# A change to a kernel

A Trainium2 kernel in raw Bass. Each change is traced through the code before it is run; then its result is given, and at the end why.

## The inputs

From the reference program:

~~~python
kernel_name = 'mk_cond_resid_d2_seqx_r2_fb6e60'
~~~

The reference program's inputs, by name, type and shape:

~~~text
x: float32 [8, 512, 512]
cond_1024: float32 [8, 512]
L0_cond_Wx: float32 [512, 2048]
L0_cond_Wh: float32 [512, 2048]
L0_cond_b: float32 [2048]
L1_cond_conv_b: float32 [512]
L1_cond_Wp: float32 [512, 128]
L1_cond_bp: float32 [128]
L1_cond_Ws: float32 [512, 64]
L1_cond_bs: float32 [64]
L1_cond_A_log: float32 [64]
L1_cond_dt_log: float32 [64]
L1_cond_Wo: float32 [64, 512]
L1_cond_bo: float32 [512]
~~~

## The kernel

This version passes the check below. Parts that the changes do not touch are left out, as marked.

~~~python
import concourse.bass as bass
from concourse import mybir
from contextlib import ExitStack
def lstm_ssm_kernel(nc: bass.Bass, x, cond, Wx, Wh, b, conv_b, Wp, bp, Ws, bs, A_log, dt_log, Wo, bo, out):
    f32 = mybir.dt.float32
    f32r = mybir.dt.float32r
    f16 = mybir.dt.float16
    bf16 = mybir.dt.bfloat16
    i32 = mybir.dt.int32
    ALU = mybir.AluOpType
    ACT = mybir.ActivationFunctionType
    NB, T, D, H, G, N = 8, 512, 512, 512, 4, 64
    KC = D // 128
    TB = 32
    NBLK = T // TB
    COLS = NB * TB
    TAPS = 8
    HALO = (TAPS - 1) * NB
    ROW = HALO + COLS
    TT = TB // 2
    NG = T // TT
    SC = 4096.0
    XR = 4
    HS = 4
    SERIES = 7
    ctx = ExitStack()
    with ctx:
        def sb(name, shape, dt=f32):
            return ctx.enter_context(nc.sbuf_tensor(name, shape, dt))
        def bank(name):
            return ctx.enter_context(nc.psum_tensor(name, [128, 512], f32))
        def sem(name):
            return ctx.enter_context(nc.semaphore(name))
# ... lines 34 to 38 left out
        xh = sb("xh", [128, 2, KC, 128], f32r)
        xl = sb("xl", [128, 2, KC, 128], f32r)
        xs = sb("xs", [128, KC, 512])
        seed = sb("seed", [128, 2, TT // 2, 2, 256])
        mask = sb("mask", [128, 2])
        yt = sb("yt", [128, XR, KC, ROW])
        h32 = sb("h32", [128, KC, HS, NB])
# ... lines 46 to 48 left out
        cvot = sb("cvot", [128, 2048])
        xn = sb("xn", [128, 2, D])
        wp = sb("wp", [128, KC, 2 * N])
        ws = sb("ws", [128, KC, N])
        woa = sb("woa", [N + 1, D])
        vec = sb("vec", [52, 128])
        vecT = sb("vecT", [128, 52])
        sml = sb("sml", [5, N])
        smT = sb("smT", [N, 5])
        smC = sb("smC", [128, 2])
# ... lines 59 to 61 left out
        top = sb("top", [128, 8])
# ... lines 63 to 79 left out
        dec = sb("dec", [N, TB])
        dtv = sb("dtv", [N, 2])
        decay = sb("decay", [N, 1])
        cv = cvot[:, 0:KC * COLS].rearrange("p (c n) -> p c n", c=KC)
        ot = cvot[:, KC * COLS:2048].rearrange("p (i d) -> p i d", i=2)
        scratch = nc.dram_tensor("xw_rows", [2, KC, 128, 512], f32, kind="Internal").ap()
        rec = [bank("recA"), bank("recB")]
# ... lines 87 to 89 left out
        pbc = bank("pbc")
# ... lines 91 to 93 left out
        s_late = sem("s_late")
        s_wx = [sem(f"s_wx{g}") for g in range(G)]
        s_wh = [sem(f"s_wh{k}") for k in range(KC)]
        s_bias = sem("s_bias")
        s_rows = [sem(f"s_rows{c}") for c in range(KC)]
        s_seedin = sem("s_seedin")
        s_out = [sem(f"s_out{i}") for i in range(2)]
        s_zero, s_ident = sem("s_zero"), sem("s_ident")
        s_os = [sem(f"s_os{q}") for q in range(2)]
        s_h32 = [sem(f"s_h32{q}") for q in range(2)]
        s_rec = [sem(f"s_rec{q}") for q in range(2)]
        s_xtr, s_xmm = sem("s_xtr"), sem("s_xmm")
        s_umm, s_bcmm, s_omm = sem("s_umm"), sem("s_bcmm"), sem("s_omm")
        s_vt, s_st, s_bits, s_top = sem("s_vt"), sem("s_st"), sem("s_bits"), sem("s_top")
        s_tr = [sem(f"s_tr{q}") for q in range(2)]
        s_add = [sem(f"s_add{q}") for q in range(2)]
# ... lines 110 to 112 left out
        s_h = [sem(f"s_h{q}") for q in range(2)]
        s_max, s_scale, s_wlo, s_first, s_bl, s_hz, s_mask = (
            sem(n) for n in ("s_max", "s_scale", "s_wlo", "s_first", "s_bl", "s_hz", "s_mask"))
        s_yadd, s_halo, s_conv = sem("s_yadd"), sem("s_halo"), sem("s_conv")
        s_wxh, s_wxl, s_xlow = sem("s_wxh"), sem("s_wxl"), sem("s_xlow")
        s_vecT, s_smT, s_ones, s_dec = (sem(n) for n in ("s_vecT", "s_smT", "s_ones", "s_dec"))
        s_den, s_rcp, s_w, s_w2, s_ser, s_sp = (sem(n) for n in ("s_den", "s_rcp", "s_w", "s_w2", "s_ser", "s_sp"))
# ... lines 120 to 122 left out
        s_seed = [sem(f"s_seed{q}") for q in range(2)]
        s_whi = sem("s_whi")
        s_xev, s_wev, s_oev = sem("s_xev"), sem("s_wev"), sem("s_oev")
        s_abs, s_pos, s_ssig, s_ct, s_usb = (sem(n) for n in ("s_abs", "s_pos", "s_ssig", "s_ct", "s_usb"))
        convb_col = lambda c: vecT[:, 16 + c:17 + c]
        cond_col = lambda k, c: vecT[:, 20 + 4 * k + c:21 + 4 * k + c]
        wxv = Wx.rearrange("(k p) (g c n) -> p k g c n", p=128, g=G, c=KC)
        whv = Wh.rearrange("(k p) n -> p k n", p=128)
        wxm = [[w[:, :, :].rearrange("p k (g c j u) -> p k c j g u", g=G, c=KC, j=4) for w in (wxh, wxl)]][0]
        bm = bhl[:, :].rearrange("p (g c j u) -> p c j g u", g=G, c=KC, j=4)
        wst = seed[:, :, :, :, :].rearrange("p s t q f -> p (s t q f)").rearrange("p (k n) -> p k n", k=KC)
        def steps_of(a, m, i):
            return a[:, TB * m + TT * i:TB * m + TT * i + TT, :]
        def stage(c):
            flat = cvot[:, :] if c % 2 else yt[:, 2:4, :, :].rearrange("p m k r -> p (m k r)")[:, 0:KC * H]
            return flat.rearrange("p (k g n) -> p k g n", k=KC, g=G)
        def due(t, first, rate, count):
            return range(max(0, (t - first) * rate), min(count, (t - first + 1) * rate))
        LAST = NBLK - 2
        pieces = [(n, 0, TB) for n in range(NBLK - 1)] + [(NBLK - 1, a, e) for a, e in ((0, 16), (16, 32))]
        NP = len(pieces)
        pieces_of = {n: [i for i, p in enumerate(pieces) if p[0] == n] for n in range(NBLK)}
        MANY = (5, 7, 12)
        EARLY = 8
        def span(i):
            n, a, e = pieces[i]
            return n, a, e, NB * (e - a)
        def parts_of(i):
            n, a, e, cols = span(i)
            down = list(range(TAPS - 1, -1, -1))
            return [(a, e, down)] if i < NP - 1 else [(a, e - 2 * HS, down), (e - 2 * HS, e, down[::-1])]
        def conv_order(i):
            groups = ((0, 1), (2, 3)) if i < LAST else (range(KC),)
            order = [(part, c, z) for part in range(len(parts_of(i))) for cs in groups for z in range(TAPS) for c in cs]
            if i == NP - 1:
                late = [(1, c, z) for cs in ((0, 1), (2, 3)) for z in range(TAPS // 2, TAPS) for c in cs]
                order[-len(late):] = late
            return order
        conv_count = {}
        for i in range(NP):
            for part, c, z in conv_order(i):
                conv_count[i, c, part, z] = len(conv_count) + 1
        def rcp_parts(key):
            return 1 if key < 2 or span(key - 2)[3] <= COLS // 2 else 4
        rcp_count = [sum(rcp_parts(f) for f in range(key + 1)) for key in range(NP + 2)]
        def soft_order(key):
            return ["abs", "pos", "sig"], ["den"] + ["rcp"] * rcp_parts(key) + ["w", "w2", "top"] + ["term"] * SERIES + ["sum"]
        def post_order(i):
            on_act, on_dve = soft_order(i + 2)
            return ["u"] + on_act + ["c"] + on_dve + ["drive"] + ["scan"] * NB + ["ys"]
        par_order = sum(soft_order(0), []) + ["dtv"] + sum(soft_order(1), []) + ["dtv", "decay"]
        PAR = (6, 3)
        conv_when, post_when, u_when, bc_when, out_when = {}, {}, {}, {}, {}
        begin = T - TB - 1
        for i, (n, a, e) in enumerate(pieces):
            if i < LAST:
                base = TB * n + TB
                conv_when[i] = [(0, KC * TAPS, base + 1, 2)]
                u_when[i] = [base + 10 + k for k in range(KC)]
                bc_when[i] = [base + z for z in (14, 15, 17, 18)]
                post_when[i] = (base + 19, 2)
                out_when[n, 0] = (base + 36, base + 37, base + 38)
                out_when[n, 1] = (base + 39, base + 41, base + 42)
                continue
            many = MANY[i - LAST]
            slot = max(begin + 1, TB * n + e)
            jobs = len(conv_order(i))
            conv_when[i] = []
            rest = 0
            if i == NP - 1:
                slot = max(begin + 1, T - 2 * HS)
                conv_when[i].append((0, KC * TAPS, slot, EARLY))
                slot = max(slot + KC * TAPS // 8, T - HS)
                conv_when[i].append((KC * TAPS, 3 * KC * TAPS // 2, slot, EARLY))
                slot = max(slot + 2, T)
                rest = 3 * KC * TAPS // 2
            u_when[i] = [slot + 1] * KC
            conv_when[i].append((rest, jobs, slot, many))
            slot += (jobs - rest - 1) // many + 1
            gap = (2, 1, 0)[i - LAST]
            bc_when[i] = [slot + gap * k // 2 for k in range(KC)]
            begin = slot + 3 * gap // 2 + 1
            post_when[i] = (begin, many)
            slot = begin + (len(post_order(i)) - 1) // many + 2
            if i == LAST:
# ... lines 208 to 212 left out
        END = slot + 1
        def x_base(g):
            return TT * (g - 2) + 1
        def ev_when(g):
            return x_base(g) + KC - 1
        load_of = [0] * (END + 1)
        for i in range(NP):
            if i < LAST:
                for k in range(KC):
                    load_of[u_when[i][k]] += 2
                    load_of[bc_when[i][k]] += 2
        for (n, i), when in out_when.items():
            load_of[when[0]] += 2
            load_of[when[1]] += 2
# ... lines 227 to 240 left out
        def tiles_done(t):
            return sum(1 for j in range(quota[t][1]) if project[j][1:] == (KC - 1, 3))
        block = ctx.enter_context(nc.Block())
        @block.sync
        def _(sync):
            def load_x(g):
                if g >= 2:
                    sync.wait_ge(s_xtr, g - 1)
                sync.dma_start(xn[:, g % 2, :], steps_of(x, g // 2, g % 2)).then_inc(s_xn[g % 2], 16)
            def rows_out(g, c):
                sync.wait_ge(s_wev, KC * g + c + 1)
                sync.dma_start(scratch[g % 2, c, :, :], xs[:, c, :]).then_inc(s_rows[c], 16)
            def rows_back(g, c):
                if c == 0 and g >= 2:
                    sync.wait_ge(s_seed[1], TT * (g - 1))
                if c == 0 and g == 0:
                    sync.wait_ge(s_whi, KC)
                    sync.wait_ge(s_wlo, KC)
                sync.wait_ge(s_rows[c], 16 * (g + 1))
                back = scratch[g % 2, c, :, :].rearrange("(t q) (j f) -> j q t f", q=2 * NB, j=4)
                for j in range(4):
                    sync.dma_start(seed[32 * j:32 * j + 2 * NB, g % 2, :, c // 2, 128 * (c % 2):128 * (c % 2) + 128],
                                   back[j]).then_inc(s_seedin, 16)
            load_x(0)
            load_x(1)
            sync.dma_start(vec[0:16, :], b.rearrange("(r p) -> r p", p=128)).then_inc(s_par, 16)
# ... lines 267 to 273 left out
                sync.dma_start(xs[z:z + 1, :, :].rearrange("p c n -> p (c n)"),
                               b.rearrange("(a n) -> a n", a=1)).then_inc(s_bias, 16)
            for k in range(KC):
                sync.dma_start(wst[:, k, :], whv[:, k, :]).then_inc(s_wh[k], 16)
            for c in range(KC):
                if c >= 2:
                    sync.wait_ge(s_wxl, c - 1)
                for k in range(KC):
                    sync.dma_start(stage(c)[:, k, :, :], wxv[:, k, :, c, :]).then_inc(s_wx[c], 16)
            for c in range(KC):
                rows_out(0, c)
                if c:
                    rows_back(0, c - 1)
            rows_back(0, KC - 1)
            sync.dma_start(wp[:, :, :], Wp.rearrange("(k p) n -> p k n", p=128)).then_inc(s_late, 16)
            sync.dma_start(ws[:, :, :], Ws.rearrange("(k p) n -> p k n", p=128)).then_inc(s_late, 16)
            sync.dma_start(woa[0:N, :], Wo).then_inc(s_late, 16)
            sync.dma_start(woa[N:N + 1, :], bo.rearrange("(a n) -> a n", a=1)).then_inc(s_late, 16)
            sync.dma_start(smC[N:2 * N, 0:1], bp[N:2 * N].rearrange("(p a) -> p a", a=1)).then_inc(s_late, 16)
            sync.dma_start(smC[N:2 * N, 1:2], bs.rearrange("(p a) -> p a", a=1)).then_inc(s_late, 16)
            load_x(2)
            load_x(3)
            for t in range(END):
                if t % TT == TT // 2 and 4 <= t // TT + 3 < NG:
                    load_x(t // TT + 3)
                if t < T - TT:
                    for c in range(tiles_done(t - 1) if t % TT else 0, tiles_done(t)):
                        rows_out(t // TT + 1, c)
                        rows_back(t // TT + 1, c)
                for n in range(NBLK):
                    for i in range(2):
                        if out_when[n, i][2] == t:
# ... lines 306 to 311 left out
        def _(pool):
            pool.memset(ident[:, :], 0.0).then_inc(s_zero, 1)
            pool.wait_ge(s_zero, 1)
            pool.affine_select(out=ident[:, :], in_=ident[:, :], compare_op=ALU.not_equal, fill=1.0, base=0,
                               pattern=[[-1, 128]], channel_multiplier=1).then_inc(s_ident, 1)
            for t in range(T):
                pool.wait_ge(s_tg[0], t + 1)
                pool.tensor_scalar(osc[0][:, :], act[0][:, 2, :], 1.0, SC, ALU.add, ALU.mult).then_inc(s_os[0], 1)
                for q in range(2):
                    pool.wait_ge(s_tc[q], t + 1)
                    pool.wait_ge(s_os[q], t + 1)
                    if t % HS == 0 and t and q == 0:
                        pool.wait_ge(s_yadd, t // HS)
                    pool.tensor_tensor(h32[:, 2 * q:2 * q + 2, t % HS, :],
                                       osc[q][:, :].rearrange("p (c b) -> p c b", c=2),
                                       tc[q][:, :].rearrange("p (c b) -> p c b", c=2), ALU.mult).then_inc(s_h32[q], 1)
        @block.tensor
        def _(pe):
# ... lines 330 to 352 left out
            def recur(t, half, k):
                if half == 0 and k % 2 == 0:
                    pe.wait_ge(s_h[k // 2], t + 1)
                if k == 0:
                    pe.wait_ge(s_seed[half], t + 1)
                for h in (h0b if t == 0 else [hb[(t - 1) % 2]]):
                    for w in (whi, wlo):
                        for j in range(4):
                            ins = pe.matmul(rec[half][32 * j:32 * j + 2 * NB, 0:256].rearrange("p (c f) -> p c f", c=2),
                                            h[:, k, :],
                                            w[:, k, :, :].rearrange("p (c j) f -> p c j f", j=4)[:, 2 * half:2 * half + 2, j, :],
                                            start=False, stop=(k == KC - 1), skip_group_check=True)
                if k == KC - 1:
                    ins.then_inc(s_rec[half], 1)
            def y_u(i, k):
                n, a, e, cols = span(i)
                if k == 0:
                    pe.wait_ge(s_yadd, (TB * n + e - 1) // HS + 1)
                    if i:
                        pe.wait_ge(s_usb, i)
                for z in range(2):
                    some = slice(z * cols // 2, z * cols // 2 + cols // 2)
                    src = yt[:, n % XR, k, HALO + NB * a:HALO + NB * e]
                    ins = pe.matmul(pu[N * z:N * z + N, some], ws[:, k, :], src[:, some],
                                    start=(k == 0), stop=(k == KC - 1))
                if k == KC - 1:
                    ins.then_inc(s_umm, 1)
            def y_bc(i, k):
                n, a, e, cols = span(i)
                if k == 0 and i:
                    pe.wait_ge(s_ct, i)
                pe.wait_ge(s_conv, max(conv_count[i, k, p, TAPS - 1] for p in range(len(parts_of(i)))))
                ins = pe.matmul(pbc[:, 0:cols], wp[:, k, :], cv[:, k, 0:cols], start=(k == 0), stop=(k == KC - 1))
                if k == KC - 1:
                    ins.then_inc(s_bcmm, 1)
            def o_residual(n, i, c):
                if c == 0:
                    pe.wait_ge(s_yadd, (TB * n + TT * i + TT - 1) // HS + 1)
                    if (n, i) != (0, 0):
                        pe.wait_ge(s_oev, 2 * n + i)
                pe.matmul(po[:, 128 * c:128 * c + 128], yt[:, n % XR, c, HALO + 128 * i:HALO + 128 * i + 128],
                          ident[:, :], start=(c == 0), stop=False, is_transpose=True)
# ... lines 395 to 402 left out
            def beside(t):
                for i in range(NP):
                    for k in range(KC):
                        if u_when[i][k] == t:
                            y_u(i, k)
                    for k in range(KC):
                        if bc_when[i][k] == t:
                            y_bc(i, k)
                for n in range(NBLK):
                    for i in range(2):
                        if out_when[n, i][0] == t:
                            for c in range(KC):
                                o_residual(n, i, c)
                        for z in range(2):
                            if out_when[n, i][1 + z] == t:
                                o_matmul(n, i, z)
                for g in range(2, NG):
                    for k in range(KC):
                        if x_base(g) + k == t:
                            x_transpose(g, k)
                for c, k, part in project[slice(*quota[t])]:
                    x_project(t // TT + 1, c, k, part)
# ... lines 425 to 441 left out
            for t in range(END):
# ... lines 443 to 448 left out
                    recur(t, 1, 1)
                    recur(t, 1, 2)
                    recur(t, 1, 3)
                if t == TB:
                    pe.wait_ge(s_late, 16 * 6)
                beside(t)
        @block.scalar
        def _(act_eng):
# ... lines 457 to 473 left out
            def x_rows(g, c):
# ... lines 475 to 481 left out
                act_eng.activation(dst[:, :, 0:3, :], src[:, :, 0:3, :], ACT.Copy, scale=scale[:, 2:3])
                act_eng.activation(dst[:, :, 3, :], src[:, :, 3, :], ACT.Copy, scale=scale[:, 3:4]).then_inc(s_wev, 1)
            def seeds(t, q):
                if t % TT == 0 and q == 0:
                    act_eng.wait_ge(s_seedin, 256 * (t // TT + 1))
                act_eng.activation(rec[q][:, 0:256], seed[:, t // TT % 2, t % TT // 2, q, :],
                                   ACT.Copy, scale=mask[:, t % 2:t % 2 + 1]).then_inc(s_seed[q], 1)
            def soft(key, name, src, bias, cols):
                if name == "abs":
                    act_eng.activation(av[:, 0:cols], src, ACT.Abs, bias=bias).then_inc(s_abs, 1)
                elif name == "pos":
                    act_eng.activation(sp[:, 0:cols], src, ACT.Relu, bias=bias).then_inc(s_pos, 1)
                elif name == "sig":
                    act_eng.wait_ge(s_abs, key + 1)
                    act_eng.activation(sg[:, 0:cols], av[:, 0:cols], ACT.Sigmoid, scale=-1.0).then_inc(s_ssig, 1)
            def post(i, name):
                n, a, e, cols = span(i)
                half = cols // 2
                if name == "u":
                    act_eng.wait_ge(s_umm, i + 1)
                    if i:
                        act_eng.wait_ge(s_scan, i)
                    else:
                        act_eng.wait_ge(s_dtv, 2)
                        act_eng.wait_ge(s_late, 16 * 6)
                    act_eng.activation(us[:, 0:half], pu[0:N, 0:half], ACT.Identity, bias=smT[:, 2:3])
                    act_eng.activation(us[:, half:cols], pu[N:2 * N, half:cols], ACT.Identity,
                                       bias=smC[N:2 * N, 1:2]).then_inc(s_usb, 1)
                elif name == "c":
                    if i:
                        act_eng.wait_ge(s_ys, i)
                    act_eng.activation(ct[:, 0:cols], pbc[N:2 * N, 0:cols], ACT.Tanh,
                                       bias=smC[N:2 * N, 0:1]).then_inc(s_ct, 1)
                else:
                    if name == "abs":
                        act_eng.wait_ge(s_bcmm, i + 1)
                    soft(i + 2, name, pbc[0:N, 0:cols], smT[:, 0:1], cols)
            def param(j):
                key = 0 if j < par_order.index("dtv") else 1
                col = (4, 3)[key]
                if par_order[j] == "abs":
                    if key:
                        act_eng.wait_ge(s_dtv, 1)
                    else:
                        act_eng.wait_ge(s_smT, 1)
                soft(key, par_order[j], smT[:, col:col + 1], 0.0, 1)
# ... lines 528 to 532 left out
            def beside(t):
                for i in range(NP):
                    order = post_order(i)
                    for j in due(t, *post_when[i], len(order)):
                        post(i, order[j])
                for j in due(t, *PAR, len(par_order)):
                    param(j)
                for n in range(NBLK):
                    for i in range(2):
                        if out_when[n, i][2] == t:
                            o_store(n, i)
                for g in range(2, NG):
                    for part in range(2):
                        if ev_when(g) + part == t:
                            x_evacuate(g, part)
                for c, k, part in project[slice(*quota[t])]:
                    if part == 3:
                        x_rows(t // TT + 1, c)
            def gates(t, q):
                act_eng.wait_ge(s_add[q], t + 1)
                act_eng.activation(act[q][:, 0:G, :].rearrange("p g n -> p (g n)"),
                                   pre[q][:, :, :, :].rearrange("p g c b -> p (g c b)"), ACT.Tanh, scale=gain).then_inc(s_tg[q], 1)
            def opened(t):
                act_eng.wait_ge(s_tg[1], t + 1)
                act_eng.activation(osc[1][:, :], act[1][:, 2, :], ACT.Copy, bias=SC, scale=SC).then_inc(s_os[1], 1)
            def tanh_c(t, q):
                act_eng.wait_ge(s_c[q], t + 2)
                act_eng.activation(tc[q][:, :], act[q][:, 4, :], ACT.Tanh, scale=0.5).then_inc(s_tc[q], 1)
# ... lines 561 to 565 left out
            act_eng.reg_load(gain, scale[0:1, 1:2].bitcast(i32))
            for k in range(KC):
                dst = whi[:, k, :, :].rearrange("p c (g u) -> p g c u", g=G)
                src = wst[:, k, :].rearrange("p (g c u) -> p g c u", g=G, u=32)
                act_eng.activation(dst[:, 0:3, :, :], src[:, 0:3, :, :], ACT.Copy, scale=scale[:, 0:1])
                act_eng.activation(dst[:, 3, :, :], src[:, 3, :, :], ACT.Copy, scale=top[:, 7:8]).then_inc(s_whi, 1)
            for c in range(KC):
                x_rows(0, c)
# ... lines 574 to 590 left out
        def _(dve):
            def x_low(g, part):
                m, i = g // 2, g % 2
                if part == 0:
                    dve.wait_ge(s_xev, g + 1)
                    if g >= 2:
                        dve.wait_ge(s_xmm, KC * (g - 1))
                ks = slice(2 * part, 2 * part + 2)
                ins = dve.tensor_tensor(xl[:, g % 2, ks, :], yt[:, m % XR, ks, HALO + 128 * i:HALO + 128 * i + 128],
                                        xh[:, g % 2, ks, :].bitcast(f32), ALU.subtract)
                if part:
                    ins.then_inc(s_xlow, 1)
# ... lines 603 to 610 left out
            def w_low(k):
                dve.wait_ge(s_whi, k + 1)
                for g in range(G):
                    ins = dve.scalar_tensor_tensor(
                        wlo[:, k, :, :].rearrange("p c (g u) -> p g c u", g=G)[:, g, :, :],
                        wst[:, k, :].rearrange("p (g c u) -> p g c u", g=G, u=32)[:, g, :, :],
                        top[:, 7:8] if g == 3 else scale[:, 0:1],
                        whi[:, k, :, :].rearrange("p c (g u) -> p g c u", g=G)[:, g, :, :], ALU.mult, ALU.subtract)
                ins.then_inc(s_wlo, 1)
            def open_(t, q):
                dve.wait_ge(s_rec[q], t + 1)
                dve.transpose(tr[q][:, :, :, :, :].rearrange("p c g z b -> p (c g z b)"),
                              rec[q][:, 0:256]).then_inc(s_tr[q], 1)
# ... lines 624 to 653 left out
            def y_halo(n):
                if n == 0:
                    dve.memset(yt[:, 0, :, 0:HALO], 0.0).then_inc(s_halo, 1)
                    return
                dve.wait_ge(s_yadd, TB * n // HS)
                dve.tensor_copy(yt[:, n % XR, :, 0:HALO], yt[:, (n - 1) % XR, :, COLS:ROW]).then_inc(s_halo, 1)
            def conv(i, part, c, z):
                n, a, e, cols = span(i)
                lo, hi, taps = parts_of(i)[part]
                k = taps[z]
                cvv = cv[:, c, NB * (lo - a):NB * (hi - a)]
                src = yt[:, n % XR, c, NB * (lo + k):NB * (hi + k)]
                last = hi - 1 + k - (TAPS - 1)
                if last >= 0 and (z == 0 or part):
                    dve.wait_ge(s_yadd, (TB * n + last) // HS + 1)
                if z == 0:
                    dve.wait_ge(s_halo, n + 1)
                    if i:
                        dve.wait_ge(s_bcmm, i)
                    dve.tensor_scalar(cvv, src, cond_col(k, c), convb_col(c), ALU.mult, ALU.add).then_inc(s_conv, 1)
                else:
                    dve.wait_ge(s_conv, conv_count[i, c, part, z - 1])
                    dve.scalar_tensor_tensor(cvv, src, cond_col(k, c), cvv, ALU.mult, ALU.add).then_inc(s_conv, 1)
            def soft(key, name, z, cols):
                S = lambda a: a[:, 0:cols]
                if name == "den":
                    dve.wait_ge(s_ssig, key + 1)
                    dve.tensor_scalar(S(av), S(sg), -1.0, 2.0, ALU.mult, ALU.add).then_inc(s_den, 1)
                elif name == "rcp":
                    some = slice(z * cols // rcp_parts(key), (z + 1) * cols // rcp_parts(key))
                    dve.wait_ge(s_den, key + 1)
                    dve.reciprocal(acc[:, some], av[:, some]).then_inc(s_rcp, 1)
                elif name == "w":
                    dve.wait_ge(s_rcp, rcp_count[key])
                    dve.tensor_tensor(S(sg), S(sg), S(acc), ALU.mult).then_inc(s_w, 1)
                elif name == "w2":
                    dve.wait_ge(s_w, key + 1)
                    dve.tensor_tensor(S(w2), S(sg), S(sg), ALU.mult).then_inc(s_w2, 1)
                elif name == "top":
                    dve.wait_ge(s_w2, key + 1)
                    dve.tensor_scalar(S(acc), S(w2), 1.0 / (2 * SERIES + 1), None, ALU.mult).then_inc(s_ser, 1)
                elif name == "term":
                    i = SERIES - 1 - z
                    dve.wait_ge(s_ser, (SERIES + 1) * key + 1 + z)
                    dve.scalar_tensor_tensor(S(acc), S(acc), 1.0 / (2 * i + 1), S(w2) if i else S(sg),
                                             ALU.add, ALU.mult).then_inc(s_ser, 1)
                elif name == "sum":
                    dve.wait_ge(s_ser, (SERIES + 1) * (key + 1))
                    dve.wait_ge(s_pos, key + 1)
                    dve.scalar_tensor_tensor(S(sp), S(acc), 2.0, S(sp), ALU.mult, ALU.add).then_inc(s_sp, 1)
            def post(i, name, z):
                n, a, e, cols = span(i)
                if name == "drive":
                    dve.wait_ge(s_sp, i + 3)
                    dve.wait_ge(s_usb, i + 1)
                    dve.scalar_tensor_tensor(sp[:, 0:cols], sp[:, 0:cols], dtv[:, 0:1], us[:, 0:cols],
                                             ALU.mult, ALU.mult).then_inc(s_drive, 1)
                elif name == "scan":
                    if z == 0:
                        dve.wait_ge(s_drive, i + 1)
                    init = 0.0
                    if i:
                        before = pieces[i - 1][2] - pieces[i - 1][1]
                        init = st[:, (i - 1) % 2, before - 1, z:z + 1]
                    ins = dve.tensor_tensor_scan(st[:, i % 2, 0:e - a, z], dec[:, 0:e - a], sp[:, z:cols:NB], init,
                                                 ALU.mult, ALU.add)
                    if z == NB - 1:
                        ins.then_inc(s_scan, 1)
                elif name == "ys":
                    dve.wait_ge(s_scan, i + 1)
                    dve.wait_ge(s_ct, i + 1)
                    if n >= 2:
                        dve.wait_ge(s_omm, 2 * (n - 2) + 2)
                    dve.tensor_tensor(ys[0:N, n % 2, NB * a:NB * e], ct[:, 0:cols],
                                      st[:, i % 2, 0:e - a, :].rearrange("p t b -> p (t b)"),
                                      ALU.mult).then_inc(s_ys, 1)
                else:
                    soft(i + 2, name, z, cols)
            def param(j):
                key = 0 if j <= par_order.index("dtv") else 1
                name = par_order[j]
                if name == "dtv":
                    dve.wait_ge(s_sp, key + 1)
                    dve.tensor_copy(dtv[:, key:key + 1], sp[:, 0:1]).then_inc(s_dtv, 1)
                elif name == "decay":
                    dve.wait_ge(s_dtv, 2)
                    dve.tensor_tensor(decay[:, :], dtv[:, 0:1], dtv[:, 1:2], ALU.mult).then_inc(s_dec, 1)
                    dve.wait_ge(s_dec, 2)
                    dve.tensor_scalar(decay[:, :], decay[:, :], -1.0, 1.0, ALU.mult, ALU.add).then_inc(s_dec, 1)
                    dve.wait_ge(s_dec, 3)
                    dve.tensor_scalar(dec[:, :], dec[:, :], decay[:, 0:1], None, ALU.mult).then_inc(s_dec, 1)
                else:
                    z = par_order[:j].count(name) - key * (SERIES if name == "term" else 1)
                    soft(key, name, z, 1)
            def beside(t):
                if (t + 1) % TB == 0 and t + 1 < T:
                    y_halo((t + 1) // TB)
                for i in range(NP):
                    order = conv_order(i)
                    for lo, hi, first, rate in conv_when[i]:
                        for j in due(t, first, rate, hi - lo):
                            conv(i, *order[lo + j])
                    order = post_order(i)
                    for j in due(t, *post_when[i], len(order)):
                        post(i, order[j], order[:j].count(order[j]))
                for g in range(2, NG):
                    for part in range(2):
                        if ev_when(g) + 2 + part == t:
                            x_low(g, part)
                for j in due(t, *PAR, len(par_order)):
                    param(j)
            dve.memset(ys[N:N + 1, :, :], 1.0).then_inc(s_ones, 1)
            dve.memset(dec[:, :], 1.0).then_inc(s_dec, 1)
            for q in range(2):
                dve.memset(act[q][:, 4, :], 0.0).then_inc(s_c[q], 1)
# ... lines 769 to 805 left out
                dve.sem_inc(s_h[q], 1)
            for k in range(KC):
                dve.wait_ge(s_wh[k], 16)
                dve.tensor_reduce(top[:, k:k + 1], wst[:, k, :], mybir.AxisListType.X, ALU.max,
                                  apply_absolute_value=True).then_inc(s_max, 1)
            dve.wait_ge(s_max, KC)
            dve.tensor_reduce(top[:, 4:5], top[:, 0:KC], mybir.AxisListType.X, ALU.max).then_inc(s_max, 1)
            dve.wait_ge(s_ident, 1)
            dve.wait_ge(s_max, KC + 1)
# ... lines 815 to 853 left out
_INS = ['x', 'cond_1024', 'L0_cond_Wx', 'L0_cond_Wh', 'L0_cond_b', 'L1_cond_conv_b', 'L1_cond_Wp', 'L1_cond_bp',
        'L1_cond_Ws', 'L1_cond_bs', 'L1_cond_A_log', 'L1_cond_dt_log', 'L1_cond_Wo', 'L1_cond_bo']
_OUTS = [((8, 512, 512), 'float32')]
def kernel(**inputs):
# ... lines 858 to 863 left out
    for name in _INS:
        a = _np.ascontiguousarray(inputs[name])
        arrays[f"in_{name}_dram"] = a
        args.append(nc.dram_tensor(f"in_{name}_dram", a.shape, _mybir.dt.from_np(a.dtype), kind="ExternalInput").ap())
    for i, (shape, dtype) in enumerate(_OUTS):
        dt = _mybir.dt.from_np(_np.dtype(dtype))
        args.append(nc.dram_tensor(f"out_{i}_dram", shape, dt, kind="ExternalOutput").ap())
# ... lines 871 to 875 left out
~~~

## The check

Each version is built for the chip and then run in the instruction-level simulator with its race detector on. The run must end, and the outputs must be finite and agree with the reference within bounds. A version can fail by a data race, a semaphore race, a deadlock, NaN or inf, wrong values, a read of memory that it has not written, or a refusal by the build. The simulator fills memory that was never written with NaN and refuses most reads of bytes that still belong to an earlier tile. The race detector takes semaphore waits and drains, with what follows from them, as order. Queue order serves between TensorE's matmuls and transposes, except in the row-tile case below; on another engine it does not order a compute instruction's write after an earlier compute instruction's read, whatever the distance. It also counts as data races, when nothing orders them, two engines on one PSUM bank and 32-partition quadrant, reads included; two matmuls from different row tiles of one tiling mode into one bank and quadrant; and two Pool instructions in which different Q7 cores both read or both write the same 16 partitions, the cores being counted from each operand's start partition. A wait on an engine's compute instruction covers its earlier compute instructions. Most reads of SBUF or PSUM bytes last written under another tensor's name are refused, padding included.

## Change 1, to the kernel above

~~~diff
--- before.py
+++ after.py
@@ -19,6 +19,7 @@
     ROW = HALO + COLS
     TT = TB // 2
     NG = T // TT
+    TS = 8
     SC = 4096.0
     XR = 4
     HS = 4
@@ -39,7 +40,7 @@
         xh = sb("xh", [128, 2, KC, 128], f32r)
         xl = sb("xl", [128, 2, KC, 128], f32r)
         xs = sb("xs", [128, KC, 512])
-        seed = sb("seed", [128, 2, TT // 2, 2, 256])
+        seed = sb("seed", [128, 2, TS // 2, 2, 256])
         mask = sb("mask", [128, 2])
         yt = sb("yt", [128, XR, KC, ROW])
         h32 = sb("h32", [128, KC, HS, NB])
@@ -49,6 +50,7 @@
         cvot = sb("cvot", [128, 2048])
         xn = sb("xn", [128, 2, D])
         wp = sb("wp", [128, KC, 2 * N])
+        wpk = sb("wpk", [128, TAPS, KC, 2 * N])
         ws = sb("ws", [128, KC, N])
         woa = sb("woa", [N + 1, D])
         vec = sb("vec", [52, 128])
@@ -80,7 +82,6 @@
         dec = sb("dec", [N, TB])
         dtv = sb("dtv", [N, 2])
         decay = sb("decay", [N, 1])
-        cv = cvot[:, 0:KC * COLS].rearrange("p (c n) -> p c n", c=KC)
         ot = cvot[:, KC * COLS:2048].rearrange("p (i d) -> p i d", i=2)
         scratch = nc.dram_tensor("xw_rows", [2, KC, 128, 512], f32, kind="Internal").ap()
         rec = [bank("recA"), bank("recB")]
@@ -103,7 +104,7 @@
         s_h32 = [sem(f"s_h32{q}") for q in range(2)]
         s_rec = [sem(f"s_rec{q}") for q in range(2)]
         s_xtr, s_xmm = sem("s_xtr"), sem("s_xmm")
-        s_umm, s_bcmm, s_omm = sem("s_umm"), sem("s_bcmm"), sem("s_omm")
+        s_umm, s_bcmm, s_omm, s_cbmm = sem("s_umm"), sem("s_bcmm"), sem("s_omm"), sem("s_cbmm")
         s_vt, s_st, s_bits, s_top = sem("s_vt"), sem("s_st"), sem("s_bits"), sem("s_top")
         s_tr = [sem(f"s_tr{q}") for q in range(2)]
         s_add = [sem(f"s_add{q}") for q in range(2)]
@@ -113,7 +114,7 @@
         s_h = [sem(f"s_h{q}") for q in range(2)]
         s_max, s_scale, s_wlo, s_first, s_bl, s_hz, s_mask = (
             sem(n) for n in ("s_max", "s_scale", "s_wlo", "s_first", "s_bl", "s_hz", "s_mask"))
-        s_yadd, s_halo, s_conv = sem("s_yadd"), sem("s_halo"), sem("s_conv")
+        s_yadd, s_halo, s_wpk, s_cb = sem("s_yadd"), sem("s_halo"), sem("s_wpk"), sem("s_cb")
         s_wxh, s_wxl, s_xlow = sem("s_wxh"), sem("s_wxl"), sem("s_xlow")
         s_vecT, s_smT, s_ones, s_dec = (sem(n) for n in ("s_vecT", "s_smT", "s_ones", "s_dec"))
         s_den, s_rcp, s_w, s_w2, s_ser, s_sp = (sem(n) for n in ("s_den", "s_rcp", "s_w", "s_w2", "s_ser", "s_sp"))
@@ -130,7 +131,8 @@
         whv = Wh.rearrange("(k p) n -> p k n", p=128)
         wxm = [[w[:, :, :].rearrange("p k (g c j u) -> p k c j g u", g=G, c=KC, j=4) for w in (wxh, wxl)]][0]
         bm = bhl[:, :].rearrange("p (g c j u) -> p c j g u", g=G, c=KC, j=4)
-        wst = seed[:, :, :, :, :].rearrange("p s t q f -> p (s t q f)").rearrange("p (k n) -> p k n", k=KC)
+        wst = [seed[:, k, :, :, :].rearrange("p t q f -> p (t q f)") if k < 2 else
+               wpk[:, 4 * k - 8:4 * k - 4, :, :].rearrange("p z c n -> p (z c n)") for k in range(KC)]
         def steps_of(a, m, i):
             return a[:, TB * m + TT * i:TB * m + TT * i + TT, :]
         def stage(c):
@@ -142,26 +144,18 @@
         pieces = [(n, 0, TB) for n in range(NBLK - 1)] + [(NBLK - 1, a, e) for a, e in ((0, 16), (16, 32))]
         NP = len(pieces)
         pieces_of = {n: [i for i, p in enumerate(pieces) if p[0] == n] for n in range(NBLK)}
-        MANY = (5, 7, 12)
+        MANY = (4, 6, 12)
         EARLY = 8
         def span(i):
             n, a, e = pieces[i]
             return n, a, e, NB * (e - a)
-        def parts_of(i):
+        def conv_order(i):
             n, a, e, cols = span(i)
-            down = list(range(TAPS - 1, -1, -1))
-            return [(a, e, down)] if i < NP - 1 else [(a, e - 2 * HS, down), (e - 2 * HS, e, down[::-1])]
-        def conv_order(i):
-            groups = ((0, 1), (2, 3)) if i < LAST else (range(KC),)
-            order = [(part, c, z) for part in range(len(parts_of(i))) for cs in groups for z in range(TAPS) for c in cs]
-            if i == NP - 1:
-                late = [(1, c, z) for cs in ((0, 1), (2, 3)) for z in range(TAPS // 2, TAPS) for c in cs]
-                order[-len(late):] = late
-            return order
-        conv_count = {}
-        for i in range(NP):
-            for part, c, z in conv_order(i):
-                conv_count[i, c, part, z] = len(conv_count) + 1
+            if i < NP - 1:
+                return [(c, k, a, e) for k in range(TAPS) for c in range(KC)]
+            reach = [min(e, e - HS + TAPS - 1 - k) for k in range(TAPS)]
+            return ([(c, k, a, reach[k]) for k in range(TAPS) for c in range(KC)] +
+                    [(c, k, reach[k], e) for k in range(TAPS) for c in range(KC) if reach[k] < e])
         def rcp_parts(key):
             return 1 if key < 2 or span(key - 2)[3] <= COLS // 2 else 4
         rcp_count = [sum(rcp_parts(f) for f in range(key + 1)) for key in range(NP + 2)]
@@ -172,36 +166,34 @@
             return ["u"] + on_act + ["c"] + on_dve + ["drive"] + ["scan"] * NB + ["ys"]
         par_order = sum(soft_order(0), []) + ["dtv"] + sum(soft_order(1), []) + ["dtv", "decay"]
         PAR = (6, 3)
-        conv_when, post_when, u_when, bc_when, out_when = {}, {}, {}, {}, {}
-        begin = T - TB - 1
+        WPK = (14, 2)
+        CB = 24
+        conv_when, post_when, u_when, out_when = {}, {}, {}, {}
+        begin = T - TB + 1
         for i, (n, a, e) in enumerate(pieces):
+            jobs = len(conv_order(i))
             if i < LAST:
                 base = TB * n + TB
-                conv_when[i] = [(0, KC * TAPS, base + 1, 2)]
+                slow = i < LAST - 2
+                conv_when[i] = [(0, 12, base + 5, 2), (12, jobs, base + 11, 1)] if slow else [(0, jobs, base + 5, 2)]
                 u_when[i] = [base + 10 + k for k in range(KC)]
-                bc_when[i] = [base + z for z in (14, 15, 17, 18)]
-                post_when[i] = (base + 19, 2)
-                out_when[n, 0] = (base + 36, base + 37, base + 38)
-                out_when[n, 1] = (base + 39, base + 41, base + 42)
+                slot = base + (31 if slow else 21)
+                post_when[i] = (slot, 2)
+                out_when[n, 0] = (slot + 17, slot + 18, slot + 19)
+                out_when[n, 1] = (slot + 20, slot + 22, slot + 23)
                 continue
             many = MANY[i - LAST]
             slot = max(begin + 1, TB * n + e)
-            jobs = len(conv_order(i))
-            conv_when[i] = []
-            rest = 0
             if i == NP - 1:
-                slot = max(begin + 1, T - 2 * HS)
-                conv_when[i].append((0, KC * TAPS, slot, EARLY))
-                slot = max(slot + KC * TAPS // 8, T - HS)
-                conv_when[i].append((KC * TAPS, 3 * KC * TAPS // 2, slot, EARLY))
-                slot = max(slot + 2, T)
-                rest = 3 * KC * TAPS // 2
-            u_when[i] = [slot + 1] * KC
-            conv_when[i].append((rest, jobs, slot, many))
-            slot += (jobs - rest - 1) // many + 1
-            gap = (2, 1, 0)[i - LAST]
-            bc_when[i] = [slot + gap * k // 2 for k in range(KC)]
-            begin = slot + 3 * gap // 2 + 1
+                conv_when[i] = [(0, KC * TAPS, T - HS, EARLY), (KC * TAPS, jobs, T, jobs)]
+                u_when[i] = [T] * KC
+                slot = T + 1
+            else:
+                rate = (3, 5)[i - LAST]
+                conv_when[i] = [(0, jobs, slot, rate)]
+                u_when[i] = [slot + 1] * KC
+                slot += (jobs - 1) // rate + 1
+            begin = slot
             post_when[i] = (begin, many)
             slot = begin + (len(post_order(i)) - 1) // many + 2
             if i == LAST:
@@ -220,7 +212,9 @@
             if i < LAST:
                 for k in range(KC):
                     load_of[u_when[i][k]] += 2
-                    load_of[bc_when[i][k]] += 2
+            for lo, hi, first, rate in conv_when[i]:
+                for j in range(lo, hi):
+                    load_of[first + (j - lo) // rate] += 2
         for (n, i), when in out_when.items():
             load_of[when[0]] += 2
             load_of[when[1]] += 2
@@ -249,18 +243,21 @@
                 sync.dma_start(xn[:, g % 2, :], steps_of(x, g // 2, g % 2)).then_inc(s_xn[g % 2], 16)
             def rows_out(g, c):
                 sync.wait_ge(s_wev, KC * g + c + 1)
+                if c == 0 and g >= 2:
+                    sync.wait_ge(s_seedin, 512 * (g - 1))
                 sync.dma_start(scratch[g % 2, c, :, :], xs[:, c, :]).then_inc(s_rows[c], 16)
-            def rows_back(g, c):
-                if c == 0 and g >= 2:
-                    sync.wait_ge(s_seed[1], TT * (g - 1))
-                if c == 0 and g == 0:
-                    sync.wait_ge(s_whi, KC)
-                    sync.wait_ge(s_wlo, KC)
+            def rows_back(g, c, z):
+                if c == 0:
+                    if 2 * g + z >= 2:
+                        sync.wait_ge(s_seed[1], TS * (2 * g + z - 1))
+                    elif z == 0:
+                        sync.wait_ge(s_whi, KC)
+                        sync.wait_ge(s_wlo, KC)
                 sync.wait_ge(s_rows[c], 16 * (g + 1))
                 back = scratch[g % 2, c, :, :].rearrange("(t q) (j f) -> j q t f", q=2 * NB, j=4)
                 for j in range(4):
-                    sync.dma_start(seed[32 * j:32 * j + 2 * NB, g % 2, :, c // 2, 128 * (c % 2):128 * (c % 2) + 128],
-                                   back[j]).then_inc(s_seedin, 16)
+                    sync.dma_start(seed[32 * j:32 * j + 2 * NB, z, :, c // 2, 128 * (c % 2):128 * (c % 2) + 128],
+                                   back[j, :, TS // 2 * z:TS // 2 * z + TS // 2, :]).then_inc(s_seedin, 16)
             load_x(0)
             load_x(1)
             sync.dma_start(vec[0:16, :], b.rearrange("(r p) -> r p", p=128)).then_inc(s_par, 16)
@@ -274,7 +271,7 @@
                 sync.dma_start(xs[z:z + 1, :, :].rearrange("p c n -> p (c n)"),
                                b.rearrange("(a n) -> a n", a=1)).then_inc(s_bias, 16)
             for k in range(KC):
-                sync.dma_start(wst[:, k, :], whv[:, k, :]).then_inc(s_wh[k], 16)
+                sync.dma_start(wst[k], whv[:, k, :]).then_inc(s_wh[k], 16)
             for c in range(KC):
                 if c >= 2:
                     sync.wait_ge(s_wxl, c - 1)
@@ -283,8 +280,10 @@
             for c in range(KC):
                 rows_out(0, c)
                 if c:
-                    rows_back(0, c - 1)
-            rows_back(0, KC - 1)
+                    rows_back(0, c - 1, 0)
+            rows_back(0, KC - 1, 0)
+            for c in range(KC):
+                rows_back(0, c, 1)
             sync.dma_start(wp[:, :, :], Wp.rearrange("(k p) n -> p k n", p=128)).then_inc(s_late, 16)
             sync.dma_start(ws[:, :, :], Ws.rearrange("(k p) n -> p k n", p=128)).then_inc(s_late, 16)
             sync.dma_start(woa[0:N, :], Wo).then_inc(s_late, 16)
@@ -294,12 +293,15 @@
             load_x(2)
             load_x(3)
             for t in range(END):
+                if t % TT == 0 and TT <= t < T:
+                    for c in range(KC):
+                        rows_back(t // TT, c, 1)
                 if t % TT == TT // 2 and 4 <= t // TT + 3 < NG:
                     load_x(t // TT + 3)
                 if t < T - TT:
                     for c in range(tiles_done(t - 1) if t % TT else 0, tiles_done(t)):
                         rows_out(t // TT + 1, c)
-                        rows_back(t // TT + 1, c)
+                        rows_back(t // TT + 1, c, 0)
                 for n in range(NBLK):
                     for i in range(2):
                         if out_when[n, i][2] == t:
@@ -377,13 +379,30 @@
                                     start=(k == 0), stop=(k == KC - 1))
                 if k == KC - 1:
                     ins.then_inc(s_umm, 1)
-            def y_bc(i, k):
+            def conv_bias():
+                pe.wait_ge(s_late, 16 * 6)
+                pe.wait_ge(s_vecT, 1)
+                for c in range(KC):
+                    ins = pe.matmul(pbc[:, 0:1], wp[:, c, :], convb_col(c), start=(c == 0), stop=(c == KC - 1))
+                ins.then_inc(s_cbmm, 1)
+            def conv(i, j):
                 n, a, e, cols = span(i)
-                if k == 0 and i:
-                    pe.wait_ge(s_ct, i)
-                pe.wait_ge(s_conv, max(conv_count[i, k, p, TAPS - 1] for p in range(len(parts_of(i)))))
-                ins = pe.matmul(pbc[:, 0:cols], wp[:, k, :], cv[:, k, 0:cols], start=(k == 0), stop=(k == KC - 1))
-                if k == KC - 1:
+                order = conv_order(i)
+                c, k, lo, hi = order[j]
+                if j == 0:
+                    if i == 0:
+                        pe.wait_ge(s_cb, 2)
+                        pe.wait_ge(s_wpk, TAPS * KC)
+                    else:
+                        pe.wait_ge(s_ct, i)
+                    pe.wait_ge(s_halo, n + 1)
+                last = hi - 1 + k - (TAPS - 1)
+                if last >= 0:
+                    pe.wait_ge(s_yadd, (TB * n + last) // HS + 1)
+                ins = pe.matmul(pbc[:, NB * (lo - a):NB * (hi - a)], wpk[:, k, c, :],
+                                yt[:, n % XR, c, NB * (lo + k):NB * (hi + k)],
+                                start=(j == 0), stop=(j == len(order) - 1), skip_group_check=True)
+                if j == len(order) - 1:
                     ins.then_inc(s_bcmm, 1)
             def o_residual(n, i, c):
                 if c == 0:
@@ -405,9 +424,9 @@
                     for k in range(KC):
                         if u_when[i][k] == t:
                             y_u(i, k)
-                    for k in range(KC):
-                        if bc_when[i][k] == t:
-                            y_bc(i, k)
+                    for lo, hi, first, rate in conv_when[i]:
+                        for j in due(t, first, rate, hi - lo):
+                            conv(i, lo + j)
                 for n in range(NBLK):
                     for i in range(2):
                         if out_when[n, i][0] == t:
@@ -449,8 +468,8 @@
                     recur(t, 1, 1)
                     recur(t, 1, 2)
                     recur(t, 1, 3)
-                if t == TB:
-                    pe.wait_ge(s_late, 16 * 6)
+                if t == CB:
+                    conv_bias()
                 beside(t)
         @block.scalar
         def _(act_eng):
@@ -482,9 +501,9 @@
                 act_eng.activation(dst[:, :, 0:3, :], src[:, :, 0:3, :], ACT.Copy, scale=scale[:, 2:3])
                 act_eng.activation(dst[:, :, 3, :], src[:, :, 3, :], ACT.Copy, scale=scale[:, 3:4]).then_inc(s_wev, 1)
             def seeds(t, q):
-                if t % TT == 0 and q == 0:
-                    act_eng.wait_ge(s_seedin, 256 * (t // TT + 1))
-                act_eng.activation(rec[q][:, 0:256], seed[:, t // TT % 2, t % TT // 2, q, :],
+                if t % TS == 0 and q == 0:
+                    act_eng.wait_ge(s_seedin, 256 * (t // TS + 1))
+                act_eng.activation(rec[q][:, 0:256], seed[:, t // TS % 2, t % TS // 2, q, :],
                                    ACT.Copy, scale=mask[:, t % 2:t % 2 + 1]).then_inc(s_seed[q], 1)
             def soft(key, name, src, bias, cols):
                 if name == "abs":
@@ -566,7 +585,7 @@
             act_eng.reg_load(gain, scale[0:1, 1:2].bitcast(i32))
             for k in range(KC):
                 dst = whi[:, k, :, :].rearrange("p c (g u) -> p g c u", g=G)
-                src = wst[:, k, :].rearrange("p (g c u) -> p g c u", g=G, u=32)
+                src = wst[k].rearrange("p (g c u) -> p g c u", g=G, u=32)
                 act_eng.activation(dst[:, 0:3, :, :], src[:, 0:3, :, :], ACT.Copy, scale=scale[:, 0:1])
                 act_eng.activation(dst[:, 3, :, :], src[:, 3, :, :], ACT.Copy, scale=top[:, 7:8]).then_inc(s_whi, 1)
             for c in range(KC):
@@ -613,7 +632,7 @@
                 for g in range(G):
                     ins = dve.scalar_tensor_tensor(
                         wlo[:, k, :, :].rearrange("p c (g u) -> p g c u", g=G)[:, g, :, :],
-                        wst[:, k, :].rearrange("p (g c u) -> p g c u", g=G, u=32)[:, g, :, :],
+                        wst[k].rearrange("p (g c u) -> p g c u", g=G, u=32)[:, g, :, :],
                         top[:, 7:8] if g == 3 else scale[:, 0:1],
                         whi[:, k, :, :].rearrange("p c (g u) -> p g c u", g=G)[:, g, :, :], ALU.mult, ALU.subtract)
                 ins.then_inc(s_wlo, 1)
@@ -657,23 +676,15 @@
                     return
                 dve.wait_ge(s_yadd, TB * n // HS)
                 dve.tensor_copy(yt[:, n % XR, :, 0:HALO], yt[:, (n - 1) % XR, :, COLS:ROW]).then_inc(s_halo, 1)
-            def conv(i, part, c, z):
-                n, a, e, cols = span(i)
-                lo, hi, taps = parts_of(i)[part]
-                k = taps[z]
-                cvv = cv[:, c, NB * (lo - a):NB * (hi - a)]
-                src = yt[:, n % XR, c, NB * (lo + k):NB * (hi + k)]
-                last = hi - 1 + k - (TAPS - 1)
-                if last >= 0 and (z == 0 or part):
-                    dve.wait_ge(s_yadd, (TB * n + last) // HS + 1)
-                if z == 0:
-                    dve.wait_ge(s_halo, n + 1)
-                    if i:
-                        dve.wait_ge(s_bcmm, i)
-                    dve.tensor_scalar(cvv, src, cond_col(k, c), convb_col(c), ALU.mult, ALU.add).then_inc(s_conv, 1)
-                else:
-                    dve.wait_ge(s_conv, conv_count[i, c, part, z - 1])
-                    dve.scalar_tensor_tensor(cvv, src, cond_col(k, c), cvv, ALU.mult, ALU.add).then_inc(s_conv, 1)
+            def scaled(j):
+                k, c = j // KC, j % KC
+                if j == 0:
+                    dve.wait_ge(s_late, 16 * 6)
+                dve.tensor_scalar(wpk[:, k, c, :], wp[:, c, :], cond_col(k, c), None, ALU.mult).then_inc(s_wpk, 1)
+            def bias_sum():
+                dve.wait_ge(s_cbmm, 1)
+                dve.tensor_tensor(smT[:, 0:1], smT[:, 0:1], pbc[0:N, 0:1], ALU.add).then_inc(s_cb, 1)
+                dve.tensor_tensor(smC[N:2 * N, 0:1], smC[N:2 * N, 0:1], pbc[N:2 * N, 0:1], ALU.add).then_inc(s_cb, 1)
             def soft(key, name, z, cols):
                 S = lambda a: a[:, 0:cols]
                 if name == "den":
@@ -749,10 +760,6 @@
                 if (t + 1) % TB == 0 and t + 1 < T:
                     y_halo((t + 1) // TB)
                 for i in range(NP):
-                    order = conv_order(i)
-                    for lo, hi, first, rate in conv_when[i]:
-                        for j in due(t, first, rate, hi - lo):
-                            conv(i, *order[lo + j])
                     order = post_order(i)
                     for j in due(t, *post_when[i], len(order)):
                         post(i, order[j], order[:j].count(order[j]))
@@ -762,6 +769,10 @@
                             x_low(g, part)
                 for j in due(t, *PAR, len(par_order)):
                     param(j)
+                for j in due(t, *WPK, TAPS * KC):
+                    scaled(j)
+                if t == CB + 1:
+                    bias_sum()
             dve.memset(ys[N:N + 1, :, :], 1.0).then_inc(s_ones, 1)
             dve.memset(dec[:, :], 1.0).then_inc(s_dec, 1)
             for q in range(2):
@@ -806,7 +817,7 @@
                 dve.sem_inc(s_h[q], 1)
             for k in range(KC):
                 dve.wait_ge(s_wh[k], 16)
-                dve.tensor_reduce(top[:, k:k + 1], wst[:, k, :], mybir.AxisListType.X, ALU.max,
+                dve.tensor_reduce(top[:, k:k + 1], wst[k], mybir.AxisListType.X, ALU.max,
                                   apply_absolute_value=True).then_inc(s_max, 1)
             dve.wait_ge(s_max, KC)
             dve.tensor_reduce(top[:, 4:5], top[:, 0:KC], mybir.AxisListType.X, ALU.max).then_inc(s_max, 1)
~~~

### Trace

1. The hunks, in the diff's order:
   - `TS = 8` is added. `seed` shrinks to [128,2,4,2,256], and `wpk` [128,8,4,128] is new.
   - `cv` goes; `ot` stays in `cvot`.
   - Semaphores: `s_cbmm`, `s_wpk` and `s_cb` are new, and `s_conv` is gone.
   - `wst` becomes four views: seed slots 0 and 1, then the two halves of `wpk`.
   - `conv_order` now gives PE jobs. `MANY`, `conv_when`, `post_when`, `out_when` and `load_of` change, and `bc_when` is removed.
   - Sync: `rows_out` gains an `s_seedin` wait. `rows_back` takes a half `z`, and half 1 is issued separately.
   - PE: `conv_bias` and `conv` write bank `pbc`; `y_bc` goes.
   - ACT: `seeds` works per 8 steps on `s_seedin`.
   - DVE: the conv goes. `scaled` writes `wpk`, and `bias_sum` rewrites `smT` and `smC`.

2. Space and views. `seed` goes from 8192 to 4096 floats per partition and `wpk` adds 4096, so the total does not change. `wst[0]` and `wst[1]` are 4·2·256 = 2048 floats. `wst[2]` is `wpk[:, 0:4]` and `wst[3]` is `wpk[:, 4:8]`, each 4·4·128 = 2048. The shapes close. Both seed slots are filled on all 128 partitions by the Wh load, so the rows that the row DMAs skip hold finite data under the name `seed`.

3. Does `scaled` overwrite `wpk` while Wh is still being read? It starts at t=14 on DVE. ACT's reads end in `s_whi`, on which `w_low` waits. DVE's own reads end in `s_wlo`, and sync waits `s_wlo, KC` before the first seed DMA; ACT seeds, PE recurs, and `open_` waits `s_rec`. That chain orders the write after the reads. `s_late` ≥ 96 covers `wp`. The columns 20+4k+c reach 51, the last of `vecT`. Its writer's lines are left out.

4. `conv_bias` at t=24: `wp[:, c, :]` is 128×128 and `convb_col(c)` is 128×1, all fp32, into `pbc[:, 0:1]`. `bias_sum` waits `s_cbmm` and takes one PSUM input per instruction, at matching partitions 0 and 64. ACT reads the new `smT` column 0 only after `s_bcmm` ≥ 1, which follows `pe.wait_ge(s_cb, 2)`. `param` reads columns 4 and 3, which are disjoint. Closed.

5. `conv` accumulation. Piece 0: 32 jobs, and j=0 (k=0, c=0) writes all 256 columns with `start`. The rest add to set bits. Last piece (a=16, e=32): reach is 32,32,32,32,31,30,29,28, so job 0 covers all 128 columns. Jobs 32 to 47 add the missing ends of taps 4 to 7. Every column of every tap is added once. The taps keep `yt[..., NB*(lo+k):NB*(hi+k)]`, and the bias is linear, so the arithmetic matches.

6. Waits of `conv`. Middle piece n: the first job is at 32n+37, and `last` is 24 for k=0 and 31 for k=7, so `s_yadd` reaches 8(n+1). In the last piece the first part has `last` ≤ 27, needing 127 groups at t=508. DVE makes that group from steps up to 507, which need no PE work past `recur(508)`. The removed DVE conv asked for the same count at 508. `s_ct, i` frees `pbc`: the "c" read follows "abs" and "pos" on ACT. No deadlock appears here.

7. Later reads of `yt`. A slow piece convolves until base+30 and `o_residual` reads at base+48 and base+51. The ring slot is refilled from `ev_when(2(n+4))` = base+68, and the PE transposes for that come later in the PE queue. The lines of `x_evacuate` are partly left out. The halo rewrite at base+95 follows `s_rec` waits that cover the conv.

8. Seed indexing. `back[j, :, 4z:4z+4, :]` is [16,4,128], the shape of the destination. ACT reads slot `t // TS % 2`, which is z, pair `t % TS // 2`. Slot reuse: batch m = 2g+z waits `s_seed[1]` ≥ 8(m-1), so batch m-2 has been read. For scratch, `rows_out(g, 0)` waits `s_seedin` ≥ 512(g-1), meaning both halves of g-2 and earlier. These close.

9. Counting `s_seedin`. One batch is 4 tiles × 4 DMAs × 16 = 256. ACT waits 256 at t=0, 512 at t=8, 768 at t=16. Can another batch's increments meet one of these waits? At start-up sync issues `rows_back(0, c, 0)` for all c, then at once `rows_back(0, c, 1)`. For the latter 2g+z = 1, so `if 2 * g + z >= 2` is false and `elif z == 0` is false. Only `s_rows[c]` ≥ 16 remains, already met by half 0. So 32 DMAs worth 512 can be in flight on one semaphore while ACT waits for 256.

10. Does the queue order them? The Trainium skill's DMA page says completion is not FIFO per issuing engine, and that two in-flight DMAs sharing one semaphore let a wait pass early, because the later one's engine completions fill the count. So half 1's increments can meet ACT's wait for 256 while part of half 0 has not landed.

11. A middle trip: at t=16g, `rows_back(g, 0, 1)` waits `s_seed[1]` ≥ 16g, which follows only ACT's steps below 16g. That implies batches up to 2g-1, not batch 2g. Batch 2g may still be in flight while ACT waits 256(2g+1). Nothing between them waits on batch 2g, and `rows_out(g+1, 0)` asks only 512g. The fault recurs.

12. Was the old form exposed too? There, batch g+1 followed `s_wev` for x_rows(g+1), which ACT issues in group g, after its wait for 256(g+1). So each batch was complete before the next began. The split lost that for half 1.

13. Weighing. Arithmetic, PSUM accumulation and `wpk` reuse close. The shared `s_seedin` does not: from the first `seeds(0, 0)` on, ACT's wait can be met by different increments, on every schedule the detector considers. The unordered `seed` read is a consequence of the same wait. The forecast is a semaphore race on `s_seedin`, with a data race on `seed` the nearest alternative report.

Verdict before the run: it fails with a semaphore race (chance of passing: 9 in 100).

### Result

The version failed with a semaphore race.

~~~text
SemaphoreRace: Activation (I-44671) waits for semaphore $117 s_seedin >= 256, which can be met by SP (I-92) (incremented it to 16), SP (I-93) (incremented it to 32), SP (I-94) (incremented it to 48), SP (I-95) (incremented it to 64), SP (I-99) (incremented it to 80), SP (I-100) (incremented it to 96), SP (I-101) (incremented it to 112), SP (I-102) (incremented it to 128), SP (I-106) (incremented it to 144), SP (I-107) (incremented it to 160), SP (I-108) (incremented it to 176), SP (I-109) (incremented it to 192), SP (I-111) (incremented it to 208), SP (I-112) (incremented it to 224), SP (I-113) (incremented it to 240), SP (I-114) (incremented it to 256) and also by SP (I-92) (incremented it to 16), SP (I-93) (incremented it to 32), SP (I-94) (incremented it to 48), SP (I-95) (incremented it to 64), SP (I-99) (incremented it to 80), SP (I-100) (incremented it to 96), SP (I-101) (increment
~~~

## Trying a fix

Steps 9 to 11 found it: in the message, Activation's I-44671 is the wait for 256 on `s_seedin`; the sixteen SP increments listed from I-92 to I-114 sum to 256, and the cut alternative reaches it too. Each seed slot needs its own semaphore.

~~~diff
--- before.py
+++ after.py
@@ -98,5 +98,5 @@
         s_bias = sem("s_bias")
         s_rows = [sem(f"s_rows{c}") for c in range(KC)]
-        s_seedin = sem("s_seedin")
+        s_seedin = [sem(f"s_seedin{z}") for z in range(2)]
         s_out = [sem(f"s_out{i}") for i in range(2)]
         s_zero, s_ident = sem("s_zero"), sem("s_ident")
@@ -245,5 +245,6 @@
                 sync.wait_ge(s_wev, KC * g + c + 1)
                 if c == 0 and g >= 2:
-                    sync.wait_ge(s_seedin, 512 * (g - 1))
+                    for z in range(2):
+                        sync.wait_ge(s_seedin[z], 256 * (g - 1))
                 sync.dma_start(scratch[g % 2, c, :, :], xs[:, c, :]).then_inc(s_rows[c], 16)
             def rows_back(g, c, z):
@@ -258,5 +259,5 @@
                 for j in range(4):
                     sync.dma_start(seed[32 * j:32 * j + 2 * NB, z, :, c // 2, 128 * (c % 2):128 * (c % 2) + 128],
-                                   back[j, :, TS // 2 * z:TS // 2 * z + TS // 2, :]).then_inc(s_seedin, 16)
+                                   back[j, :, TS // 2 * z:TS // 2 * z + TS // 2, :]).then_inc(s_seedin[z], 16)
             load_x(0)
             load_x(1)
@@ -503,5 +504,5 @@
             def seeds(t, q):
                 if t % TS == 0 and q == 0:
-                    act_eng.wait_ge(s_seedin, 256 * (t // TS + 1))
+                    act_eng.wait_ge(s_seedin[t // TS % 2], 256 * (t // TT + 1))
                 act_eng.activation(rec[q][:, 0:256], seed[:, t // TS % 2, t % TS // 2, q, :],
                                    ACT.Copy, scale=mask[:, t % 2:t % 2 + 1]).then_inc(s_seed[q], 1)
~~~

Batch m+2, the next on the same semaphore, waits `s_seed[1]` >= 8(m+1), which follows ACT's wait for batch m, so no later increment can fill it. The same order serves both waits in `rows_out`. One semaphore is added, and each count per slot is 256 a group. The remaining risk is a second fault, in the new PE convolution or in lines left out, that the early stop hid. Chance of passing: 77 in 100.

The patched version passed the check.

The pass confirms that the changes at these four places end the race. This cures it: each half's increments meet only that half's waits, and both halves still overlap, so nothing is given up. The first try's "Each seed slot needs its own semaphore" is too strong: making each batch wait until ACT had passed its wait for the batch before would also order it, at the cost of that overlap. No other place needs mending. The patched version was not run on a chip.

## Why change 1 failed

A wait for at least a count is safe only if an increment it did not count, but which could fill the count in place of one it counted, is ordered after the wait, or after the increments it counted. That is the check's rule; the Trainium skill's DMA page gives the mechanism and reports stale reads on trn2 from such sharing, so a chip would be exposed too. Before the change, each batch followed `s_wev`, which likely came after ACT's wait for the batch before.

The trace in hindsight. The forecast of the failure was right. Step 9 decided it, with step 10 giving the mechanism; its 256 per batch and 512 in flight recount correctly.

Step 8 is false in "meaning both halves of g-2 and earlier". On the shared semaphore 512(g-1) is only a sum. For `rows_out(2, 0)` the 512 may include increments of group 1's half 0, issued after `s_seed[1]` ≥ 8, which does not imply that batch 1 landed. The patched version splits that wait as well. Step 11's "That implies batches up to 2g-1" has the same flaw: ACT's wait for 512g at step 16g-8 is also a sum, and batch 2g, whose `s_seed[1]` wait asks only 16g-8, may help to meet it. Whether either flaw does harm rests on the left-out `quota`: ACT must finish an x tile of group g before its wait at step 16g-8. If it does, half 0 has lost the old order too, which step 12 tells only of half 1.

Step 12 rests on the order of `seeds` and `x_rows` in ACT's main loop, which is left out. Step 11's later recurrence was not reached: the message stops at the first wait. The patched version's pass settles for the simulator the open `vecT` writer in step 3 and the partly unseen `x_evacuate` in step 7.

To carry over. When one DMA batch is split into parts, and a part may be issued before the part before it has landed and before the wait on that part has passed, check whether they still share a semaphore: a threshold below the sum of all that may be in flight does not say which part has landed.
